# A change to a kernel

A Trainium2 kernel in raw Bass. Each change is traced through the code before it is run; then its result is given, and at the end why.

## The inputs

The reference program's inputs, by name, type and shape:

~~~text
x: float32 [625, 768]
src: int32 [20625]
dst: int32 [20625]
L0_gnn_W: float32 [768, 768]
L0_gnn_b: float32 [768]
L0_mix_W_qkv: float32 [768, 2304]
L0_mix_W_proj: float32 [768, 768]
L0_mix_b_proj: float32 [768]
L0_mix_proj_mat: float32 [266, 64]
L0_ffn_gate_w: float32 [768, 16]
L0_ffn_gate_b: float32 [16]
L0_ffn_fc1_w: float32 [16, 768, 1536]
L0_ffn_fc1_b: float32 [16, 1536]
L0_ffn_ln_w: float32 [16, 1536]
L0_ffn_ln_b: float32 [16, 1536]
L0_ffn_fc2_w: float32 [16, 1536, 768]
L0_ffn_fc2_b: float32 [16, 768]
~~~

## The kernel

This version passes the check below. Parts that the changes do not touch are left out, as marked.

~~~python
import math
from contextlib import ExitStack
import concourse.bass as bass
from concourse import mybir
F32 = mybir.dt.float32
F32R = mybir.dt.float32r
BF16 = mybir.dt.bfloat16
F16 = mybir.dt.float16
I32 = mybir.dt.int32
U32 = mybir.dt.uint32
ALU = mybir.AluOpType
ACT = mybir.ActivationFunctionType
AX = mybir.AxisListType
N, D = 625, 768
TP, NT = 125, 5
C = D // 128
EDGES = 20625
ET = EDGES // TP
HALF = 313
PACK = 4096
CHUNK, CHUNKS = 28, 5
LASTC = ET - CHUNK * CHUNKS
TILES = ET
RING = 4
H, HD, M = 12, 64, 266
MAIN = 256
TAIL = M - MAIN
TAILS = H * TAIL
MC = 112
LR = 96
E, F = 16, 1536
FC = F // 128
LN_EPS, FEAT_EPS = 1e-5, 1e-4
NEG = -1e9
TOPK = 3
SLOTS = 128
BLOCKS = NT + (E - 1) + (N * TOPK - (E - 1)) // SLOTS
TW = BLOCKS + 2
ROUND = 12582912.0
EXPERT, LAST_OF, NEW_BEFORE = range(3)
RMAX = bass.bass_isa.ReduceOp.max
AHEAD = [(0, 1, 2), (3, 4), (5,), (), (), ()]
TSPLIT = [(0, 320), (320, N)]
FIRST_TILES, PAUSE, STEPS_WITH_TILES = 18, 4, 90
HALVES = [("h", 0), ("h", 1), ("v", 0), ("v", 1), ("k", 0), ("k", 1), ("q", 0), ("q", 1)]
POOL_W1, POOL_W2 = 0, 3
def spread_tiles():
    counts, sent, owed, pause = [], FIRST_TILES, 0.0, 0
    per_step = (TILES - FIRST_TILES) / (STEPS_WITH_TILES - PAUSE * CHUNKS)
    for _ in range(96):
        n = 0
        if pause:
            pause -= 1
        else:
            owed += per_step
            while owed >= 1 and sent < TILES:
                n, sent, owed = n + 1, sent + 1, owed - 1
                if sent % CHUNK == 0:
                    pause = PAUSE
                    break
        counts.append(n)
    counts[-1] += TILES - sent
    return counts
STEP_TILES = spread_tiles()
def tiles_by(group):
    return FIRST_TILES + sum(STEP_TILES[:3 * group])
class Chain:
    def __init__(self, eng, sem, base=0):
        self.eng, self.sem, self.base, self.n = eng, sem, base, 0
    def __call__(self, ins):
        ins.then_inc(self.sem, 1)
        self.n += 1
        self.eng.wait_ge(self.sem, self.base + self.n)
def row(v):
    return v.rearrange("(a n) -> a n", a=1)
def rsqrt(dve, link, y, v, half, tmp):
    seed_i, v_i = y.bitcast(I32), v.bitcast(I32)
    link(dve.tensor_scalar(seed_i, v_i, 1, None, ALU.arith_shift_right))
    link(dve.tensor_scalar(seed_i, seed_i, -1.0, float(0x5F3759DF), ALU.mult, ALU.add))
    link(dve.tensor_scalar(half, v, -0.5, None, ALU.mult))
    for _ in range(3):
        if v.shape[-1] == 1:
            link(dve.scalar_tensor_tensor(out=tmp, in0=y, scalar=half, in1=y, op0=ALU.mult, op1=ALU.mult))
# ... lines 84 to 87 left out
def gps_kernel(nc, x, src, dst, gnn_w, gnn_b, w_qkv, w_proj, b_proj, proj_mat, gate_w, gate_b,
               fc1_w, fc1_b, ln_w, ln_b, fc2_w, fc2_b, out, xn2_dram, table_dram):
    ctx = ExitStack()
    with ctx:
        base0 = (nc.sbuf_base + 31) // 32 * 32
        def at(name, offset, shape, dt=F32):
            return nc.alloc_sbuf_tensor_at(name, shape, dt, offset=base0 + offset)
        KB6 = F * 4
        w1hi = at("w1hi", 0, [128, C, F], F32R)
        w1lo = at("w1lo", 6 * KB6, [128, C, F], F32R)
        w2hi = at("w2hi", 12 * KB6, [128, FC, D], F32R)
        w2lo = at("w2lo", 18 * KB6, [128, FC, D], F32R)
        w1raw = at("w1raw", 6 * KB6, [128, C, F])
        w2raw = at("w2raw", 18 * KB6, [128, FC, D])
        LOOP = 27 * KB6
        xg = at("xg", LOOP, [128, D])
        xthi = at("xthi", LOOP + 3072, [128, C, 128], F32R)
        xtlo = at("xtlo", LOOP + 6144, [128, C, 128], F32R)
        hid = at("hid", LOOP + 9216, [128, F])
        hthi = at("hthi", LOOP + 15360, [128, FC, 128], F32R)
        htlo = at("htlo", LOOP + 21504, [128, FC, 128], F32R)
        ysb = at("ysb", LOOP + 27648, [128, D])
        SMALL = LOOP + 30720 + 3104
# ... lines 111 to 149 left out
        def rt(name, shape, dt=F32):
            nonlocal r0
            size = 4 if dt != BF16 else 2
            t = at(name, r0, shape, dt)
            r0 += (math.prod(shape[1:]) * size + 31) // 32 * 32
            return t
# ... lines 156 to 185 left out
        def small(name, shape, dt=F32):
            nonlocal s0
            size = 2 if dt in (BF16, F16) else 4
            t = at(name, s0, shape, dt)
            s0 += (math.prod(shape[1:]) * size + 31) // 32 * 32
            return t
        assert SMALL >= 184320 + NT * D * 4
        ident = small("ident", [128, 128])
        lnwb = small("lnwb", [128, 2, E, FC])
        lnw, lnb = lnwb[:, 0, :, :], lnwb[:, 1, :, :]
        src_i = at("src_i", s0, [TP, 2, ET], I32)
        ef = at("ef", s0 + 1344, [TP, 3, ET])
# ... lines 198 to 228 left out
        bank = [ctx.enter_context(nc.psum_tensor(f"bank{b}", [128, 512], F32)) for b in range(8)]
        hid_ps = bank[0:3]
        tr_ps = bank[3:6]
        y_ps = bank[6:8]
        def sem(name):
            return ctx.enter_context(nc.semaphore(name))
        plan, uses, turn = {}, [0] * 8, 0
        def groups(keys, banks):
            nonlocal turn
            for key in keys:
                b = banks[turn % len(banks)]
                turn += 1
                uses[b] += 1
                plan[key] = (b, uses[b])
# ... lines 243 to 288 left out
        free = [sem(f"free{b}") for b in range(8)]
        def fill(pe, key):
            b, n = plan[key]
            if n > 1:
                pe.wait_ge(free[b], n - 1)
            return bank[b]
        def filled(last, key):
            last.then_inc(full[plan[key][0]], 1)
        def read(eng, key):
            b, n = plan[key]
            eng.wait_ge(full[b], n)
            return bank[b]
        def emptied(ins, key):
            ins.then_inc(free[plan[key][0]], 1)
        def sems(names):
            return [sem(n) for n in names.split()]
        ld_x = [sem(f"ld_x{i}") for i in range(NT)]
        ld_idx, ld_bias, ld_proj, ld_gate, ld_ln, ld_wp, ld_eb, ld_gb, ld_table = sems(
            "ld_idx ld_bias ld_proj ld_gate ld_ln ld_wp ld_eb ld_gb ld_table")
        st_x1, st_xn2, st_padrow, st_pad, st_slot = sems("st_x1 st_xn2 st_padrow st_pad st_slot")
        ld_w = {name: sem(f"ld_w_{name}") for name in "hvkq"}
        const_ok, route_const, sel_ok, dve_own, passed = sems("const_ok route_const sel_ok dve_own passed")
        iota_ok, norm_ok, xn_ok, xhi_ok, x_biased, oh_free, oh_ready, adj_full, adj_read, rounded, unpacked, adj_ok, h_scaled = sems(
            "iota_ok norm_ok xn_ok xhi_ok x_biased oh_free oh_ready adj_full adj_read rounded unpacked adj_ok h_scaled")
        half_hi, half_lo, vones_ok, sq_ok, sq_used, kmax_ok, kall_ok, kbias_ok, kexp_ok, k1_ok = sems(
            "half_hi half_lo vones_ok sq_ok sq_used kmax_ok kall_ok kbias_ok kexp_ok k1_ok")
        qbias_ok, q1_ok, q1t_used, bsplit_ok, bl_zero = sems("qbias_ok q1_ok q1t_used bsplit_ok bl_zero")
        x1_ok, xn2_ok, pad_ok, sc_ok, ex_ok, member_ok, slots_ok, btab_ok = sems(
            "x1_ok xn2_ok pad_ok sc_ok ex_ok member_ok slots_ok btab_ok")
        ld_w1 = [sem(f"ld_w1_{u}") for u in range(C)]
        ld_w2 = [sem(f"ld_w2_{u}") for u in range(C)]
        w1_hi, w2_hi, w1_lo, w2_lo, w1_lo_pool, w2_lo_pool, w1_used, w2_used = sems(
            "w1_hi w2_hi w1_lo w2_lo w1_lo_pool w2_lo_pool w1_used w2_used")
        gidx_ok, gathered, x_turned, xthi_ok, xtlo_ok = sems("gidx_ok gathered x_turned xthi_ok xtlo_ok")
        fc1_ok, gelu_ok, ln_own, ln_ok, h_turned, v_scaled, hthi_ok, htlo_ok = sems(
            "fc1_ok gelu_ok ln_own ln_ok h_turned v_scaled hthi_ok htlo_ok")
        fc2_ok, y_ok, sidx_ok, scattered = sems("fc2_ok y_ok sidx_ok scattered")
        def done(eng, key):
            b, n = plan[key]
            eng.wait_ge(full[b], n)
        def taken(eng, key):
            b, n = plan[key]
            eng.wait_ge(free[b], n)
        def turn_tokens(pe, name, rows, ready, per_tile, after=lambda n: None):
            for n, (kind, k) in enumerate(T8):
                ps = fill(pe, (name, kind, k))
                if kind == "c":
                    todo = [(k, i, i) for i in range(4)]
                else:
                    todo = [(c, 4, c - k) for c in range(k, min(C, k + 4))]
                for c, i, place in todo:
                    pe.wait_ge(ready, per_tile * (i + 1))
                    last = pe.transpose(ps[:, place * TP:(place + 1) * TP], rows[:, i, 128 * c:128 * c + 128], ident[0:TP, 0:TP])
                filled(last, (name, kind, k))
                after(n)
        def take_turned(act, name, to):
            for kind, k in T8:
                ps = read(act, (name, kind, k))
                if kind == "c":
                    ins = act.activation(to[:, k, 0:4 * TP], ps[:, 0:4 * TP], ACT.Copy)
                else:
                    n = min(C, k + 4) - k
                    ins = act.activation(to[:, k:k + n, 4 * TP:N],
                                         ps[:, 0:n * TP].rearrange("p (c t) -> p c t", t=TP), ACT.Copy)
                emptied(ins, (name, kind, k))
        def all_turned(eng, name):
            for kind, k in T8:
                taken(eng, (name, kind, k))
        def edge(plane, t):
            return ef[:, plane, bass.ds(t, 1)]
        def high_half(name, s):
            return {"h": hi_h[s], "v": (hi_v, hi_a)[s], "k": (hi_b, hi_a)[s], "q": (hi_b, hi_a)[s]}[name]
        def split_high(act, name, s):
            act.wait_ge(ld_w[name], 16)
            act.activation(high_half(name, s)[:, :, :], wraw[name][:, :, 384 * s:384 * s + 384], ACT.Copy).then_inc(half_hi, 1)
        def split_low(dve, name, s):
            dve.wait_ge(half_hi, HALVES.index((name, s)) + 1)
            dve.tensor_tensor(wlow[name][:, :, 384 * s:384 * s + 384], wraw[name][:, :, 384 * s:384 * s + 384],
                              high_half(name, s)[:, :, :].bitcast(F32), ALU.subtract).then_inc(half_lo, 1)
        def wait_half(pe, name, s):
            pe.wait_ge(half_lo, HALVES.index((name, s)) + 1)
        def unit(w, second, u):
            return w[:, 2 * u:2 * u + 2, :].rearrange("p c n -> p (c n)") if second else w[:, u, :]
        def split_hi(act, second, e, units):
            for u in units:
                act.wait_ge((ld_w2 if second else ld_w1)[u], 16 * e + 16)
                act.activation(unit(w2hi if second else w1hi, second, u), unit(w2raw if second else w1raw, second, u),
                               ACT.Copy).then_inc(w2_hi if second else w1_hi, 1)
        def pools(second, u):
            return u == (POOL_W2 if second else POOL_W1)
        def split_lo(eng, second, e, units):
            mine = eng.engine == mybir.EngineType.Pool
            low = (w2_lo_pool if mine else w2_lo) if second else (w1_lo_pool if mine else w1_lo)
            for u in units:
                if pools(second, u) == mine:
                    eng.wait_ge(w2_hi if second else w1_hi, C * e + u + 1)
                    eng.tensor_tensor(unit(w2lo if second else w1lo, second, u), unit(w2raw if second else w1raw, second, u),
                                      unit(w2hi if second else w1hi, second, u).bitcast(F32), ALU.subtract).then_inc(low, 1)
        def wait_split(pe, second, e, u):
            per_expert = len([v for v in range(C) if pools(second, v) == pools(second, u)])
            before = len([v for v in range(u) if pools(second, v) == pools(second, u)])
            if pools(second, u):
                pe.wait_ge(w2_lo_pool if second else w1_lo_pool, per_expert * e + before + 1)
            else:
                pe.wait_ge(w2_lo if second else w1_lo, per_expert * e + before + 1)
        def entry(eng, r, j, top):
            return eng.value_load(btab[0:1, r, bass.ds(j, 1)], min_val=0, max_val=top)
        def with_first(eng, j, do):
            with eng.If(entry(eng, LAST_OF, j, 1)):
                do(eng, False, entry(eng, EXPERT, j + 1, E - 1))
        def with_second(eng, j, do):
            with eng.If(entry(eng, NEW_BEFORE, j, 1)):
                do(eng, True, entry(eng, EXPERT, j - 1, E - 1))
        def high(*units):
            return lambda eng, second, e: split_hi(eng, second, e, units)
        def low(*units):
            return lambda eng, second, e: split_lo(eng, second, e, units)
        block = ctx.enter_context(nc.Block())
        @block.sync
        def _(sp):
# ... lines 409 to 426 left out
            fc1_units = fc1_w.rearrange("e (c p) n -> e p c n", c=C)
            fc2_units = fc2_w.rearrange("e (c p) n -> e p c n", c=FC)
            def load(second, e, u):
                if second:
                    sp.dma_start(w2raw[:, 2 * u:2 * u + 2, :], fc2_units[bass.ds(e, 1), :, 2 * u:2 * u + 2, :]
                                 .rearrange("a p c n -> (a p) c n")).then_inc(ld_w2[u], 16)
                else:
                    sp.dma_start(w1raw[:, u, :], fc1_units[bass.ds(e, 1), :, u, :]
                                 .rearrange("a p n -> (a p) n")).then_inc(ld_w1[u], 16)
            done(sp, ("kv", H - 1))
# ... lines 437 to 454 left out
            sp.wait_ge(btab_ok, 1)
            nb = sp.value_load(btab[0:1, LAST_OF, TW:TW + 1], min_val=NT + E - 1, max_val=BLOCKS)
            def load_first(j):
                with sp.If(entry(sp, LAST_OF, j, 1)):
                    e = entry(sp, EXPERT, j + 1, E - 1)
                    for u in range(C):
                        sp.wait_ge(w1_used, C * j + u + 1)
                        load(False, e, u)
            def load_second(j):
                with sp.If(entry(sp, NEW_BEFORE, j, 1)):
                    e = entry(sp, EXPERT, j - 1, E - 1)
                    for u in range(C):
                        sp.wait_ge(w2_used, C * j + u + 1)
                        load(True, e, u)
            with sp.Fori(1, nb) as j:
                load_second(j)
                load_first(j)
            load_second(nb)
            sp.wait_ge(st_x1, 16 * NT)
        @block.gpsimd
        def _(pool):
# ... lines 476 to 533 left out
            for b in range(3):
                if b:
                    pool.wait_ge(x_turned, b)
                    pool.wait_ge(gathered, 16 * b)
                pool.indirect_dma_start(out=xg[:, :], out_offset=None, in_=xn2_dram,
                                        in_offset=bass.IndirectOffsetOnAxis(ap=firstrow[:, b:b + 1].bitcast(U32), axis=0)
                                        ).then_inc(gathered, 16)
            split_lo(pool, True, 0, range(C))
            pool.wait_ge(slots_ok, 1)
            pool.wait_ge(st_pad, 16)
            for k in range(4):
                for i in range(NT):
                    pool.indirect_dma_start(
                        out=table_dram, out_offset=bass.IndirectOffsetOnAxis(ap=slot[:, k, i:i + 1], axis=0),
                        in_=pair[:, k, i, :], in_offset=None).then_inc(st_slot, 16)
            pool.wait_ge(ld_table, 16)
            def gather(b):
                pool.tensor_copy(gidx[:, 0:1], table[:, bass.ds(b, 1), 0]).then_inc(gidx_ok, 1)
                pool.wait_ge(gidx_ok, b - 2)
                pool.sem_inc(passed, 1)
                pool.indirect_dma_start(out=xg[:, :], out_offset=None, in_=xn2_dram,
                                        in_offset=bass.IndirectOffsetOnAxis(ap=gidx[:, 0:1], axis=0)).then_inc(gathered, 16)
            def take_slots(j):
                pool.tensor_copy(sidx[:, :], table[:, bass.ds(j - 1, 1), :].rearrange("p w a -> p (w a)")).then_inc(sidx_ok, 1)
            def scatter(j):
                pool.wait_ge(sidx_ok, j)
                pool.wait_ge(y_ok, j + 1)
                pool.sem_inc(passed, 1)
                pool.indirect_dma_start(out=out, out_offset=bass.IndirectOffsetOnAxis(ap=sidx[:, 0:1], axis=0),
                                        in_=ysb[:, :], in_offset=None, bounds_check=N - 1, oob_is_err=False,
                                        compute_op=ALU.add).then_inc(scattered, 16)
                pool.wait_ge(scattered, 16 * j)
            pool.wait_ge(btab_ok, 1)
            nb = pool.value_load(btab[0:1, LAST_OF, TW:TW + 1], min_val=NT + E - 1, max_val=BLOCKS)
            def low_beside_scale(j):
                def do(eng, second, e):
                    eng.wait_ge(h_turned, j)
                    split_lo(eng, second, e, (POOL_W2,))
                return do
            def low_beside_gelu(j):
                def do(eng, second, e):
                    eng.wait_ge(fc1_ok, 3 * j + 1)
                    split_lo(eng, second, e, (POOL_W1,))
                return do
            def beside_first(j):
                with_first(pool, j, low_beside_gelu(j))
                pool.wait_ge(x_turned, j + 2)
                pool.wait_ge(gathered, 16 * j + 32)
                gather(j + 2)
            with_second(pool, 1, low_beside_scale(1))
            take_slots(1)
            with pool.Fori(1, nb) as j:
                beside_first(j)
                with_second(pool, j + 1, low_beside_scale(j + 1))
                scatter(j)
                take_slots(j + 1)
            scatter(nb)
            pool.wait_ge(gathered, 16 * nb + 32)
        @block.vector
        def _(dve):
            link = Chain(dve, dve_own)
            def norm(rows, to, p, own):
                width = rows.shape[-1]
                step = 512 if width % 512 == 0 else 384
                parts = width // step
                for n in range(parts):
                    last = dve.bn_stats(st6[0:p, n, :], rows[:, n * step:(n + 1) * step])
                own(last)
                dve.sem_inc(passed, 1)
                own(dve.bn_aggr(mv[0:p, :], st6[0:p, 0:parts, :]))
                own(dve.tensor_scalar(rs[0:p, 0:1], mv[0:p, 1:2], LN_EPS, None, ALU.add))
                rsqrt(dve, own, rs[0:p, 3:4], rs[0:p, 0:1], rs[0:p, 1:2], rs[0:p, 2:3])
                return dve.tensor_scalar(to, rows, mv[0:p, 0:1], rs[0:p, 3:4], ALU.subtract, ALU.mult)
            dve.wait_ge(iota_ok, 1)
            dve.tensor_copy(iota_n[:, :], iota_i[:, :])
            dve.wait_ge(ld_idx, 32)
            dve.tensor_copy(ef[:, 0, :], src_i[:, 0, :])
            link(dve.tensor_copy(ef[:, 1, :], src_i[:, 1, :]))
# ... lines 612 to 637 left out
            def x_stats(i):
                dve.wait_ge(ld_x[i], 32)
                for n in range(2):
                    ins = dve.bn_stats(lnst[:, i, n, :], xs[:, i, 384 * n:384 * n + 384])
                return ins
            def x_lower(kind, k):
                dve.wait_ge(xhi_ok, T8.index((kind, k)) + 1)
                ps = bank[plan[("xt", kind, k)][0]]
                if kind == "c":
                    ins = dve.tensor_tensor(xlo[:, k, 0:4 * TP], ps[:, 0:4 * TP], xhi[:, k, 0:4 * TP].bitcast(F32), ALU.subtract)
                else:
                    n = min(C, k + 4) - k
                    ins = dve.tensor_tensor(xlo[:, k:k + n, 4 * TP:N], ps[:, 0:n * TP].rearrange("p (c t) -> p c t", t=TP),
                                            xhi[:, k:k + n, 4 * TP:N].bitcast(F32), ALU.subtract)
                emptied(ins, ("xt", kind, k))
# ... lines 653 to 655 left out
            link(last)
            dve.sem_inc(passed, 1)
            for i in range(NT):
                last = dve.bn_aggr(lnmv[:, i, :], lnst[:, i, :, :])
# ... lines 660 to 741 left out
            def q_bias(i, p):
                n = H * i + 2 * p
                for h in (2 * p, 2 * p + 1):
                    ps = read(dve, ("ddq", i, h))
                    last = dve.tensor_reduce(nbias[:, 3, H * i + h:H * i + h + 1], ps[0:TP, 0:M], AX.X, ALU.max, negate=True)
                link(last)
                dve.tensor_tensor(nbias[:, 3, n:n + 2], nbias[:, 3, n:n + 2], nbias[:, 1, n:n + 2],
                                  ALU.subtract).then_inc(qbias_ok, 1)
            def q_features(i):
                for h in range(H):
                    taken(dve, ("ddq", i, h))
                main = q1[i % 2][:, :, 0:MAIN]
                dve.tensor_scalar(main, main, FEAT_EPS, ratio, ALU.add, ALU.mult)
                dve.tensor_scalar(q1tail[:, i % 2, :, :], q1[i % 2][:, :, MAIN:M], FEAT_EPS, ratio,
                                  ALU.add, ALU.mult).then_inc(q1_ok, 1)
# ... lines 757 to 763 left out
                    if p == 4 and i + 1 < NT:
                        q_features(i + 1)
                    if p % 3 == 2:
                        g = p // 3
                        ps = read(dve, ("o", i, g))
                        sums = ps[0:TP, 0:6 * (HD + 1)].rearrange("p (h d) -> p h d", h=6)
                        link(dve.reciprocal(rden[:, g, :], sums[:, :, HD]))
                        emptied(dve.tensor_tensor(
                            ao[:, i, 384 * g:384 * g + 384].rearrange("p (h d) -> p h d", h=6), sums[:, :, 0:HD],
                            rden[:, g, :].unsqueeze(2).broadcast_to([TP, 6, HD]), ALU.mult), ("o", i, g))
            dve.wait_ge(ld_eb, 96)
            link(dve.tensor_copy(bh[:, :], bl[:, :]))
            link(dve.tensor_tensor(bl2[:, :], bl[:, :], bh[:, :], ALU.subtract))
            dve.tensor_copy(bsplit[0:E, :], bl[0:E, :])
            dve.tensor_copy(bsplit[32:32 + E, :], bl2[32:32 + E, :])
            link(dve.tensor_copy(bh[64:64 + E, :], bl2[64:64 + E, :]))
            link(dve.tensor_tensor(bl[64:64 + E, :], bl2[64:64 + E, :], bh[64:64 + E, :], ALU.subtract))
            dve.tensor_copy(bsplit[64:64 + E, :], bl[64:64 + E, :]).then_inc(bsplit_ok, 1)
            split_lo(dve, False, 0, range(C))
            for i in range(NT):
                for s in range(2):
                    ps = read(dve, ("pj", i, s))
                    part = xs[:, i, 384 * s:384 * s + 384]
                    last = dve.tensor_tensor(part, ps[0:TP, 0:384], part, ALU.add)
                    emptied(last, ("pj", i, s))
                taken(dve, ("pj", i, 1))
                dve.sem_inc(x1_ok, 1)
                norm(xs[:, i, :], xn2[:, i, :], TP, link).then_inc(xn2_ok, 1)
            def x_low(b):
                dve.wait_ge(xthi_ok, b + 1)
                dve.tensor_tensor(xtlo[:, 0:4, :].rearrange("p c t -> p (c t)"), tr_ps[0][:, :],
                                  xthi[:, 0:4, :].rearrange("p c t -> p (c t)").bitcast(F32), ALU.subtract)
                dve.tensor_tensor(xtlo[:, 4:6, :].rearrange("p c t -> p (c t)"), tr_ps[1][:, 0:256],
                                  xthi[:, 4:6, :].rearrange("p c t -> p (c t)").bitcast(F32), ALU.subtract).then_inc(xtlo_ok, 1)
            STEPS = 12
            def hidden_scale(j, e):
                dve.wait_ge(h_turned, j)
                for c in range(FC):
                    last = dve.tensor_scalar(hid[:, 128 * c:128 * c + 128], tr_ps[c // 4][:, 128 * (c % 4):128 * (c % 4) + 128],
                                             lnw[:, bass.ds(e, 1), c], lnb[:, bass.ds(e, 1), c], ALU.mult, ALU.add)
                last.then_inc(v_scaled, 1)
            def hidden_low(j):
                dve.wait_ge(hthi_ok, j)
                dve.tensor_tensor(htlo[:, :, :].rearrange("p c t -> p (c t)"), hid[:, :],
                                  hthi[:, :, :].rearrange("p c t -> p (c t)").bitcast(F32), ALU.subtract).then_inc(htlo_ok, 1)
            def normalise(j):
                dve.wait_ge(gelu_ok, 3 * j + 3)
                norm(hid[:, :], hid[:, :], 128, Chain(dve, ln_own, STEPS * j)).then_inc(ln_ok, 1)
            ps = read(dve, ("gate", 0))
            dve.wait_ge(ld_gb, 16)
            link(dve.tensor_tensor(sc[:, :, :], ps[0:TP, 0:NT * E].rearrange("p (i e) -> p i e", e=E),
                                   gateb[:, :].unsqueeze(1).broadcast_to([TP, NT, E]), ALU.add))
            dve.sem_inc(free[plan[("gate", 0)][0]], 1)
            link(dve.memset(sc[:, :, 0:1], NEG))
            link(dve.tensor_reduce(mx[:, :], sc[:, :, :], AX.X, ALU.max))
            dve.tensor_tensor(sc[:, :, :], sc[:, :, :], mx[:, :].unsqueeze(2).broadcast_to([TP, NT, E]),
                              ALU.subtract).then_inc(sc_ok, 1)
            dve.wait_ge(ex_ok, 1)
            link(dve.tensor_reduce(mx[:, :], sc[:, :, :], AX.X, ALU.add))
            link(dve.reciprocal(mx[:, :], mx[:, :]))
            link(dve.tensor_tensor(pr[:, :, :], sc[:, :, :], mx[:, :].unsqueeze(2).broadcast_to([TP, NT, E]), ALU.mult))
            x_low(0)
            mine = pr[:, :, :].unsqueeze(3).broadcast_to([TP, NT, E, E])
            other = pr[:, :, :].unsqueeze(2).broadcast_to([TP, NT, E, E])
            before = tri[0:TP, :, :].unsqueeze(1).broadcast_to([TP, NT, E, E])
            dve.tensor_tensor(cmp1[:, :, :, :], other, mine, ALU.is_gt)
            link(dve.tensor_tensor(cmp2[:, :, :, :], other, mine, ALU.is_equal))
            link(dve.tensor_tensor(cmp2[:, :, :, :], cmp2[:, :, :, :], before, ALU.mult))
            link(dve.tensor_tensor(cmp1[:, :, :, :], cmp1[:, :, :, :], cmp2[:, :, :, :], ALU.add))
            link(dve.tensor_reduce(rank[:, :, :], cmp1[:, :, :, :], AX.X, ALU.add))
            link(dve.tensor_scalar(member[:, :, :], rank[:, :, :], float(TOPK), None, ALU.is_lt))
            link(dve.tensor_tensor(comb[:, :, :], member[:, :, :], pr[:, :, :], ALU.mult))
            link(dve.tensor_scalar(comb[:, :, 0:1], comb[:, :, 0:1], 1.0, None, ALU.add))
            dve.memset(member[:, :, 0:1], 1.0).then_inc(member_ok, 1)
            ps = read(dve, ("cnt", 0))
            link(dve.tensor_scalar(nblk[:, :], ps[:, 0:E], 1.0 / SLOTS, (SLOTS - 1.0) / SLOTS - 0.5 + 0.5 / SLOTS,
                                   ALU.mult, ALU.add))
            dve.sem_inc(free[plan[("cnt", 0)][0]], 1)
            link(dve.tensor_scalar(nblk[:, :], nblk[:, :], ROUND, ROUND, ALU.add, ALU.subtract))
            link(dve.tensor_scalar(nblk[:, :], nblk[:, :], 1.0, None, ALU.max))
# ... lines 844 to 846 left out
            link(dve.tensor_copy(pos[:, :, :], ps[0:TP, 0:NT * E].rearrange("p (i e) -> p i e", e=E)))
            dve.sem_inc(free[plan[("pos", 0)][0]], 1)
            link(dve.tensor_scalar(quo[:, :, :], pos[:, :, :], 1.0 / SLOTS, -0.5 + 0.5 / SLOTS, ALU.mult, ALU.add))
            link(dve.tensor_scalar(quo[:, :, :], quo[:, :, :], ROUND, ROUND, ALU.add, ALU.subtract))
            link(dve.tensor_scalar(quo[:, :, :], quo[:, :, :], 1.0 - SLOTS * TW, None, ALU.mult))
            link(dve.scalar_tensor_tensor(out=pos[:, :, :], in0=pos[:, :, :], scalar=float(TW), in1=quo[:, :, :],
                                          op0=ALU.mult, op1=ALU.add))
            link(dve.tensor_tensor(pos[:, :, :], pos[:, :, :], base[0:TP, :].unsqueeze(1).broadcast_to([TP, NT, E]), ALU.add))
            dve.wait_ge(route_const, 2)
            wcol = pair[:, :, :, 1].bitcast(F32)
            for k in range(TOPK):
                dve.scalar_tensor_tensor(out=pick[:, 0, :, :], in0=rank[:, :, :], scalar=float(k), in1=pos[:, :, :],
                                         op0=ALU.is_equal, op1=ALU.mult)
                link(dve.scalar_tensor_tensor(out=pick[:, 1, :, :], in0=rank[:, :, :], scalar=float(k), in1=comb[:, :, :],
                                              op0=ALU.is_equal, op1=ALU.mult))
                dve.tensor_reduce(slotf[:, k, :], pick[:, 0, :, :], AX.X, ALU.add)
                link(dve.tensor_reduce(wcol[:, k, :], pick[:, 1, :, :], AX.X, ALU.add))
            dve.tensor_copy(wcol[:, TOPK, :], comb[:, :, 0])
            link(dve.tensor_copy(slotf[:, TOPK, :], pos[:, :, 0]))
            dve.tensor_copy(slot[:, :, :], slotf[:, :, :]).then_inc(slots_ok, 1)
            link(dve.tensor_copy(biota[:, :], biota_i[:, :]))
            link(dve.tensor_tensor(bcmp[:, :, :], base[:, :].unsqueeze(1).broadcast_to([128, TW, E]),
                                   biota[:, :].unsqueeze(2).broadcast_to([128, TW, E]), ALU.is_le))
            link(dve.tensor_reduce(bsum[:, :], bcmp[:, :, :], AX.X, ALU.add))
            dve.tensor_scalar(btab[:, EXPERT, 0:TW], bsum[:, :], -1.0, None, ALU.add)
            dve.tensor_tensor(btab[:, LAST_OF, 0:TW - 1], bsum[:, 1:TW], bsum[:, 0:TW - 1], ALU.subtract)
            dve.memset(btab[:, NEW_BEFORE, 0:2], 0)
            dve.tensor_tensor(btab[:, NEW_BEFORE, 2:TW], bsum[:, 1:TW - 1], bsum[:, 0:TW - 2], ALU.subtract)
            dve.tensor_tensor(btab[:, LAST_OF, TW:TW + 1], base[:, E - 1:E], nblk[:, E - 1:E], ALU.add).then_inc(btab_ok, 1)
            normalise(0)
            x_low(1)
            split_lo(dve, True, 0, range(C))
            taken(dve, ("lt", 0))
            dve.wait_ge(btab_ok, 1)
            nb = dve.value_load(btab[0:1, LAST_OF, TW:TW + 1], min_val=NT + E - 1, max_val=BLOCKS)
            with dve.Fori(1, nb) as j:
                hidden_scale(j, entry(dve, EXPERT, j - 1, E - 1))
                with_second(dve, j, low(4))
                hidden_low(j)
                with_second(dve, j, low(5))
                normalise(j)
                x_low(j + 1)
                with_first(dve, j, low(1, 2, 3, 4, 5))
                with_second(dve, j + 1, low(0, 1, 2))
            hidden_scale(nb, E - 1)
            with_second(dve, nb, low(4))
            hidden_low(nb)
            with_second(dve, nb, low(5))
        @block.scalar
        def _(act):
            for m in range(3):
                rows = min(MC, M - MC * m)
                for half in range(2):
                    act.dma_start(prow[0:rows, m, HD * half:HD * half + HD],
                                  proj_mat[MC * m:MC * m + rows, :]).then_inc(ld_proj, 16)
            for n, of in enumerate((ln_w, ln_b)):
                act.dma_start(lnrow[:, 2 * n:2 * n + 2, :],
                              of.rearrange("(t e) (c p) -> (e c) t p", t=2, c=FC)).then_inc(ld_ln, 16)
            ps = read(act, ("pt", 0))
            emptied(act.activation(projt[:, :], ps[:, 0:M], ACT.Copy), ("pt", 0))
            act.wait_ge(const_ok, 1)
            act.activation(xhi[:, :, N], xpad[:, :], ACT.Copy)
            split_high(act, "h", 0)
            act.wait_ge(norm_ok, 1)
            for i in range(NT):
                act.wait_ge(ld_x[i], 32)
                act.activation(xn[:, i, :], xs[:, i, :], ACT.Identity, scale=lnrs[:, 3, i:i + 1],
                               bias=lnrs[:, 4, i:i + 1]).then_inc(xn_ok, 1)
            for kind, k in T8:
                ps = read(act, ("xt", kind, k))
                if kind == "c":
                    act.activation(xhi[:, k, 0:4 * TP], ps[:, 0:4 * TP], ACT.Copy).then_inc(xhi_ok, 1)
                else:
                    n = min(C, k + 4) - k
                    act.activation(xhi[:, k:k + n, 4 * TP:N], ps[:, 0:n * TP].rearrange("p (c t) -> p c t", t=TP),
                                   ACT.Copy).then_inc(xhi_ok, 1)
            ps = read(act, ("lt", 0))
# ... lines 924 to 926 left out
            def counts(c):
# ... lines 928 to 935 left out
                act.wait_ge(adj_read, NT * c + NT)
                act.activation(pkh[:, :, :], pk[:, :, :], ACT.Copy, scale=1.0 / PACK, bias=-0.4375).then_inc(rounded, 1)
                act.wait_ge(rounded, 3 * c + 1)
                act.activation(pkh[:, :, :], pkh[:, :, :], ACT.Copy, bias=ROUND).then_inc(rounded, 1)
                act.wait_ge(rounded, 3 * c + 2)
                act.activation(pkh[:, :, :], pkh[:, :, :], ACT.Copy, bias=-ROUND).then_inc(rounded, 1)
            squares = [(n, name, of, o) for n, (name, of) in enumerate((("k", kt), ("q", qt))) for o in range(C)]
            def square(g):
                n, name, of, o = squares[g]
                taken(act, (name, o, 1))
                taken(act, (name, o, 0))
                if g >= 2:
                    act.wait_ge(sq_used, g - 1)
                act.activation(sq[:, g % 2, :], of[:, o, :], ACT.Square).then_inc(sq_ok, 1)
            def take_rows(name, i, s):
                ps = read(act, (name, i, s))
                if name == "h":
                    ins = act.activation(hrow[:, i, 384 * s:384 * s + 384], ps[0:TP, 0:384], ACT.Copy)
                else:
                    ins = act.activation(vext[:, i, 6 * s:6 * s + 6, 0:HD],
                                         ps[0:TP, 0:384].rearrange("p (h d) -> p h d", d=HD), ACT.Copy)
                emptied(ins, (name, i, s))
            def take_columns(name, o):
                for s, (a, b) in enumerate(TSPLIT):
                    ps = read(act, (name, o, s))
                    to = kt if name == "k" else qt
                    emptied(act.activation(to[:, o, a:b], ps[:, 0:b - a], ACT.Copy, scale=HD ** -0.25), (name, o, s))
            def counts_within(a, b):
                for c in range(CHUNKS + 1):
                    if a < min(CHUNK * c + CHUNK, TILES) <= b:
                        counts(c)
# ... lines 967 to 996 left out
            for i in range(NT):
                for h in range(H):
                    n = H * i + h
                    last = act.activation(kfeat[:, i, h, :], kfeat[:, i, h, :], ACT.Exp, bias=nbias[:, 2, n:n + 1])
                last.then_inc(kexp_ok, 1)
            def q_exp(i, p):
                for h in (2 * p, 2 * p + 1):
                    n = H * i + h
                    ps = read(act, ("ddq", i, h))
                    act.wait_ge(qbias_ok, H // 2 * i + p + 1)
                    emptied(act.activation(q1[i % 2][:, h, :], ps[0:TP, 0:M], ACT.Exp, bias=nbias[:, 3, n:n + 1]), ("ddq", i, h))
            def take_pair(i, p):
                ps = read(act, ("q1t", i, p))
                n = H // 2 * i + p
                if n >= 2:
                    act.wait_ge(q1t_used, n - 1)
                emptied(act.activation(q1t[:, n % 2, :, :], ps[:, 0:4 * TP].rearrange("p (m t) -> p m t", m=4), ACT.Copy),
                        ("q1t", i, p))
            def take_tail(i):
                ps = read(act, ("tail", i))
                if i >= 2:
                    done(act, ("o", i - 2, 1))
                emptied(act.activation(q1tt[:, i % 2, :], ps[0:TAILS, 0:TP], ACT.Copy), ("tail", i))
            for p in range(H // 2):
                q_exp(0, p)
            done(act, ("kv", H - 1))
            for i in range(NT):
                take_pair(i, 0)
                take_tail(i)
                if i >= 1:
                    done(act, ("tail", i - 1))
                    for p in range(H // 2):
                        done(act, ("q1t", i - 1, p))
                for p in range(H // 2):
                    if p + 1 < H // 2:
                        take_pair(i, p + 1)
                    for r in AHEAD[p] if i + 1 < NT else ():
                        q_exp(i + 1, r)
            take_turned(act, "at", aot)
            act.wait_ge(bsplit_ok, 1)
            act.wait_ge(st_padrow, 16)
            split_hi(act, False, 0, range(C))
            for i in range(NT):
                for s, n in ((0, 4), (1, 2)):
                    ps = read(act, ("x2", i, s))
                    emptied(act.activation(xn2t[:, 4 * s:4 * s + n, TP * i:TP * i + TP],
                                           ps[:, 0:n * TP].rearrange("p (c t) -> p c t", t=TP), ACT.Copy), ("x2", i, s))
            act.wait_ge(sc_ok, 1)
            act.activation(sc[:, :, :], sc[:, :, :], ACT.Exp).then_inc(ex_ok, 1)
            def hidden_high(j):
                act.wait_ge(v_scaled, j)
                act.activation(hthi[:, :, :].rearrange("p c t -> p (c t)"), hid[:, :], ACT.Copy).then_inc(hthi_ok, 1)
            def gelu(j):
                for n in range(3):
                    act.wait_ge(fc1_ok, 3 * j + n + 1)
                    act.activation(hid[:, 512 * n:512 * n + 512], hid_ps[n][:, :], ACT.Gelu).then_inc(gelu_ok, 1)
            def x_high(b):
                act.wait_ge(x_turned, b + 1)
                act.activation(xthi[:, 0:4, :].rearrange("p c t -> p (c t)"), tr_ps[0][:, :], ACT.Copy)
                act.activation(xthi[:, 4:6, :].rearrange("p c t -> p (c t)"), tr_ps[1][:, 0:256], ACT.Copy).then_inc(xthi_ok, 1)
            def weigh(j):
                act.wait_ge(fc2_ok, j)
                act.wait_ge(sidx_ok, j)
                act.activation(ysb[:, 0:384], y_ps[0][:, 0:384], ACT.Copy, scale=sidx[:, 1:2].bitcast(F32))
                act.activation(ysb[:, 384:768], y_ps[1][:, 0:384], ACT.Copy, scale=sidx[:, 1:2].bitcast(F32)).then_inc(y_ok, 1)
            act.sem_inc(y_ok, 1)
            x_high(0)
            split_hi(act, True, 0, range(C))
            gelu(0)
            x_high(1)
            act.wait_ge(btab_ok, 1)
            nb = act.value_load(btab[0:1, LAST_OF, TW:TW + 1], min_val=NT + E - 1, max_val=BLOCKS)
            with act.Fori(1, nb) as j:
                with_second(act, j, high(3, 4))
                hidden_high(j)
                with_second(act, j, high(5))
                with_first(act, j, high(0, 1, 2))
                act.wait_ge(htlo_ok, j)
                gelu(j)
                x_high(j + 1)
                with_first(act, j, high(3, 4, 5))
                with_second(act, j + 1, high(0, 1, 2))
                weigh(j)
            with_second(act, nb, high(3, 4))
            hidden_high(nb)
            with_second(act, nb, high(5))
            weigh(nb)
        @block.tensor
        def _(pe):
            pe.wait_ge(const_ok, 3)
            def count(a, b):
                for t in range(a, b):
                    c, k = divmod(t, CHUNK)
                    pe.wait_ge(oh_ready, t + 1)
                    ends = k == CHUNK - 1 or t == TILES - 1
                    for m in range(NT):
                        if k == 0 and c:
                            pe.wait_ge(adj_read, NT * (c - 1) + m + 1)
                        last = pe.matmul(bank[m][0:TP, 0:HALF], ohs[:, t % RING, TP * m:TP * m + TP],
                                         ohd[:, t % RING, 0:HALF], start=k == 0, stop=ends)
                    last.then_inc(adj_full if ends else oh_free, 1)
            count(0, 4)
            pe.wait_ge(ld_proj, 96)
            ps = fill(pe, ("pt", 0))
            for m in range(3):
                rows = min(MC, M - MC * m)
                last = pe.transpose(ps[:, MC * m:MC * m + rows], prow[0:rows, m, :], ident[0:rows, 0:rows])
            filled(last, ("pt", 0))
            turn_tokens(pe, "xt", xn, xn_ok, 1, lambda n: count(4 + n, 5 + n) if n < 6 else None)
            pe.wait_ge(ld_ln, 32)
            ps = fill(pe, ("lt", 0))
            for m in range(4):
                last = pe.transpose(ps[:, LR * m:LR * m + LR], lnrow[:, m, :], ident[0:LR, 0:LR])
            filled(last, ("lt", 0))
            count(10, FIRST_TILES)
            all_turned(pe, "xt")
            def half_squares(g):
                name, o = ("sqk", "sqq")[g // C], g % C
                ps = fill(pe, (name, 0)) if o == 0 else bank[plan[(name, 0)][0]]
                pe.wait_ge(sq_ok, g + 1)
# ... lines 1117 to 1119 left out
                if o == C - 1:
                    filled(last, (name, 0))
                    done(pe, (name, 0))
                    pe.sem_inc(sq_used, 1)
                else:
                    last.then_inc(sq_used, 1)
            def beside(group, part):
                n = 3 * group + part
                if n < len(STEP_TILES):
                    a = FIRST_TILES + sum(STEP_TILES[:n])
                    count(a, a + STEP_TILES[n])
# ... lines 1131 to 1162 left out
            def degrees(tiles):
                for o in tiles:
                    ps = fill(pe, ("deg", 0)) if o == 0 else bank[plan[("deg", 0)][0]]
                    for b in range(NT):
                        last = pe.matmul(ps[0:TP, o:o + 1], adj[:, b, TP * o:TP * o + TP], ones[0:TP, :],
                                         start=b == 0, stop=b == NT - 1)
                    if o == NT - 1:
                        filled(last, ("deg", 0))
# ... lines 1171 to 1181 left out
            def project(name, of, i, h):
                ps = fill(pe, (name, i, h))
                r = HD * (h % 2)
                filled(pe.matmul(ps[0:TP, 0:M], of[r:r + HD, h // 2, TP * i:TP * i + TP], projt[r:r + HD, :],
                                 start=True, stop=True), (name, i, h))
# ... lines 1187 to 1217 left out
            def turn_pair(i, p):
                ps = fill(pe, ("q1t", i, p))
                for k in range(4):
                    last = pe.transpose(ps[:, TP * k:TP * k + TP], q1[i % 2][:, 2 * p + k // 2, 128 * (k % 2):128 * (k % 2) + 128],
                                        ident[0:TP, 0:TP])
                filled(last, ("q1t", i, p))
            def attend(i, p):
# ... lines 1225 to 1236 left out
                if p % 3 == 2:
                    filled(last, ("o", i, g))
                    done(pe, ("o", i, g))
                    pe.sem_inc(q1t_used, 1)
                else:
                    last.then_inc(q1t_used, 1)
# ... lines 1243 to 1268 left out
            def project_out(i):
                for s in range(2):
                    ps = fill(pe, ("pj", i, s))
                    for c in range(C):
                        last = pe.matmul(ps[0:TP, 0:384], aot[:, c, TP * i:TP * i + TP], wp[:, c, 384 * s:384 * s + 384],
                                         start=c == 0, stop=c == C - 1)
                    filled(last, ("pj", i, s))
            def turn_xn2(i):
                for s, n in ((0, 4), (1, 2)):
                    ps = fill(pe, ("x2", i, s))
                    pe.wait_ge(xn2_ok, i + 1)
                    for c in range(n):
                        last = pe.transpose(ps[:, c * TP:c * TP + TP], xn2[:, i, 128 * (4 * s + c):128 * (4 * s + c) + 128], ident[0:TP, 0:TP])
                    filled(last, ("x2", i, s))
            def gate(i):
                ps = fill(pe, ("gate", 0)) if i == 0 else bank[plan[("gate", 0)][0]]
                for s in range(2):
                    taken(pe, ("x2", i, s))
                for c in range(C):
                    last = pe.matmul(ps[0:TP, E * i:E * i + E], xn2t[:, c, TP * i:TP * i + TP], gatew[:, c, :],
                                     start=c == 0, stop=c == C - 1)
                if i == NT - 1:
                    filled(last, ("gate", 0))
# ... lines 1292 to 1299 left out
            def turn_x(b):
                pe.wait_ge(gathered, 16 * b + 16)
                for c in range(C):
                    last = pe.transpose(tr_ps[c // 4][:, 128 * (c % 4):128 * (c % 4) + 128], xg[:, 128 * c:128 * c + 128], ident[:, :])
                last.then_inc(x_turned, 1)
            def turn_h(j):
                pe.wait_ge(ln_ok, j)
                for c in range(FC):
                    last = pe.transpose(tr_ps[c // 4][:, 128 * (c % 4):128 * (c % 4) + 128], hid[:, 128 * c:128 * c + 128], ident[:, :])
                last.then_inc(h_turned, 1)
            def bias(ps, e, a, b):
                return pe.matmul(ps, selw[:, bass.ds(e, 1), :].rearrange("p a t -> p (a t)"), bsplit[:, a:b],
                                 start=False, stop=True)
            def fc1(j, e, halfway=lambda: None):
                pe.wait_ge(xtlo_ok, j + 1)
                for c in range(C):
                    if c == C // 2:
                        halfway()
                    wait_split(pe, False, e, c)
                    for k, (a, w) in enumerate(((xthi, w1hi), (xthi, w1lo), (xtlo, w1hi))):
                        for n in range(3):
                            last = pe.matmul(hid_ps[n][:, :], a[:, c, :], w[:, c, 512 * n:512 * n + 512],
                                             start=c == 0 and k == 0, stop=False)
                    last.then_inc(w1_used, 1)
                for n in range(3):
                    bias(hid_ps[n][:, :], e, 512 * n, 512 * n + 512).then_inc(fc1_ok, 1)
            def fc2(j, e):
                pe.wait_ge(htlo_ok, j)
                for c in range(FC):
                    if c % 2 == 0:
                        wait_split(pe, True, e, c // 2)
                    for k, (a, w) in enumerate(((hthi, w2hi), (hthi, w2lo), (htlo, w2hi))):
                        for s in range(2):
                            last = pe.matmul(y_ps[s][:, 0:384], a[:, c, :], w[:, c, 384 * s:384 * s + 384],
                                             start=c == 0 and k == 0, stop=False)
                    if c % 2:
                        last.then_inc(w2_used, 1)
                bias(y_ps[0][:, 0:384], e, F, F + 384)
                bias(y_ps[1][:, 0:384], e, F + 384, F + D).then_inc(fc2_ok, 1)
            pe.sem_inc(w2_used, 2 * C)
            def places():
                pe.wait_ge(member_ok, 1)
                ps = fill(pe, ("cnt", 0))
                for i in range(NT):
                    last = pe.matmul(ps[:, 0:E], onesb[:, :], member[:, i, :], start=i == 0, stop=i == NT - 1)
                filled(last, ("cnt", 0))
                ps = fill(pe, ("pos", 0))
                for i in range(NT):
                    for b in range(i + 1):
                        last = pe.matmul(ps[0:TP, E * i:E * i + E], (prefix if b == i else onesb)[:, 0:TP], member[:, b, :],
                                         start=b == 0, stop=b == i)
                filled(last, ("pos", 0))
            for b in range(8):
                pe.wait_ge(free[b], uses[b] - (b == plan[("cnt", 0)][0]) - (b == plan[("pos", 0)][0]))
            turn_x(0)
            pe.wait_ge(sel_ok, 4)
            fc1(0, 0, places)
            turn_x(1)
            taken(pe, ("cnt", 0))
            taken(pe, ("pos", 0))
            pe.wait_ge(btab_ok, 1)
            nb = pe.value_load(btab[0:1, LAST_OF, TW:TW + 1], min_val=NT + E - 1, max_val=BLOCKS)
            with pe.Fori(1, nb) as j:
                e_before = entry(pe, EXPERT, j - 1, E - 1)
                e = entry(pe, EXPERT, j, E - 1)
                pe.wait_ge(xtlo_ok, j + 1)
                turn_h(j)
                fc1(j, e)
                pe.wait_ge(v_scaled, j)
                turn_x(j + 1)
                pe.wait_ge(y_ok, j)
                fc2(j, e_before)
            pe.wait_ge(xtlo_ok, nb + 1)
            turn_h(nb)
            pe.wait_ge(y_ok, nb)
            fc2(nb, E - 1)
_INS = ["x", "src", "dst", "L0_gnn_W", "L0_gnn_b", "L0_mix_W_qkv", "L0_mix_W_proj", "L0_mix_b_proj",
        "L0_mix_proj_mat", "L0_ffn_gate_w", "L0_ffn_gate_b", "L0_ffn_fc1_w", "L0_ffn_fc1_b", "L0_ffn_ln_w",
        "L0_ffn_ln_b", "L0_ffn_fc2_w", "L0_ffn_fc2_b"]
def kernel(**inputs):
    import numpy as np
    import concourse.bacc as bacc
    from concourse.bass_utils import run_bass_kernel_spmd
    nc = bacc.Bacc("TRN2", target_bir_lowering=False, num_devices=1)
    arrays, args = {}, []
    for name in _INS:
        a = np.ascontiguousarray(inputs[name])
        arrays[f"in_{name}"] = a
        args.append(nc.dram_tensor(f"in_{name}", a.shape, mybir.dt.from_np(a.dtype), kind="ExternalInput").ap())
    out = nc.dram_tensor("out", (N, D), F32, kind="ExternalOutput").ap()
    xn2_dram = nc.dram_tensor("xn2_dram", (N + 1, D), F32, kind="Internal").ap()
    table_dram = nc.dram_tensor("table_dram", (128 * TW, 2), I32, kind="Internal").ap()
    gps_kernel(nc, *args, out, xn2_dram, table_dram)
    r = run_bass_kernel_spmd(nc, [arrays], core_ids=[0])
    return r.results[0]["out"]
~~~

## The check

Each version is built for the chip and then run in the instruction-level simulator with its race detector on. The run must end, and the outputs must be finite and agree with the reference within bounds. A version can fail by a data race, a semaphore race, a deadlock, NaN or inf, wrong values, a read of memory that it has not written, or a refusal by the build. The simulator fills memory that was never written with NaN and refuses most reads of bytes that still belong to an earlier tile.

## Change 1, to the kernel above

~~~diff
--- before.py
+++ after.py
@@ -44,6 +44,7 @@
 FIRST_TILES, PAUSE, STEPS_WITH_TILES = 18, 4, 90
 HALVES = [("h", 0), ("h", 1), ("v", 0), ("v", 1), ("k", 0), ("k", 1), ("q", 0), ("q", 1)]
 POOL_W1, POOL_W2 = 0, 3
+SCALE_BY_ACT = 6
 def spread_tiles():
     counts, sent, owed, pause = [], FIRST_TILES, 0.0, 0
     per_step = (TILES - FIRST_TILES) / (STEPS_WITH_TILES - PAUSE * CHUNKS)
@@ -322,6 +323,7 @@
         gidx_ok, gathered, x_turned, xthi_ok, xtlo_ok = sems("gidx_ok gathered x_turned xthi_ok xtlo_ok")
         fc1_ok, gelu_ok, ln_own, ln_ok, h_turned, v_scaled, hthi_ok, htlo_ok = sems(
             "fc1_ok gelu_ok ln_own ln_ok h_turned v_scaled hthi_ok htlo_ok")
+        v_scaled_act, scale_turn, norm_turn = sems("v_scaled_act scale_turn norm_turn")
         fc2_ok, y_ok, sidx_ok, scattered = sems("fc2_ok y_ok sidx_ok scattered")
         def done(eng, key):
             b, n = plan[key]
@@ -567,12 +569,12 @@
             nb = pool.value_load(btab[0:1, LAST_OF, TW:TW + 1], min_val=NT + E - 1, max_val=BLOCKS)
             def low_beside_scale(j):
                 def do(eng, second, e):
-                    eng.wait_ge(h_turned, j)
+                    eng.wait_ge(scale_turn, j)
                     split_lo(eng, second, e, (POOL_W2,))
                 return do
             def low_beside_gelu(j):
                 def do(eng, second, e):
-                    eng.wait_ge(fc1_ok, 3 * j + 1)
+                    eng.wait_ge(norm_turn, j)
                     split_lo(eng, second, e, (POOL_W1,))
                 return do
             def beside_first(j):
@@ -797,8 +799,9 @@
                                   xthi[:, 4:6, :].rearrange("p c t -> p (c t)").bitcast(F32), ALU.subtract).then_inc(xtlo_ok, 1)
             STEPS = 12
             def hidden_scale(j, e):
+                dve.sem_inc(scale_turn, 1)
                 dve.wait_ge(h_turned, j)
-                for c in range(FC):
+                for c in range(SCALE_BY_ACT):
                     last = dve.tensor_scalar(hid[:, 128 * c:128 * c + 128], tr_ps[c // 4][:, 128 * (c % 4):128 * (c % 4) + 128],
                                              lnw[:, bass.ds(e, 1), c], lnb[:, bass.ds(e, 1), c], ALU.mult, ALU.add)
                 last.then_inc(v_scaled, 1)
@@ -884,6 +887,7 @@
                 with_second(dve, j, low(4))
                 hidden_low(j)
                 with_second(dve, j, low(5))
+                dve.sem_inc(norm_turn, 1)
                 normalise(j)
                 x_low(j + 1)
                 with_first(dve, j, low(1, 2, 3, 4, 5))
@@ -1043,8 +1047,15 @@
                                            ps[:, 0:n * TP].rearrange("p (c t) -> p c t", t=TP), ACT.Copy), ("x2", i, s))
             act.wait_ge(sc_ok, 1)
             act.activation(sc[:, :, :], sc[:, :, :], ACT.Exp).then_inc(ex_ok, 1)
+            def hidden_scale(j, e):
+                act.wait_ge(h_turned, j)
+                for c in range(SCALE_BY_ACT, FC):
+                    last = act.activation(hid[:, 128 * c:128 * c + 128], tr_ps[c // 4][:, 128 * (c % 4):128 * (c % 4) + 128],
+                                          ACT.Identity, scale=lnw[:, bass.ds(e, 1), c], bias=lnb[:, bass.ds(e, 1), c])
+                last.then_inc(v_scaled_act, 1)
             def hidden_high(j):
                 act.wait_ge(v_scaled, j)
+                act.wait_ge(v_scaled_act, j)
                 act.activation(hthi[:, :, :].rearrange("p c t -> p (c t)"), hid[:, :], ACT.Copy).then_inc(hthi_ok, 1)
             def gelu(j):
                 for n in range(3):
@@ -1067,6 +1078,7 @@
             act.wait_ge(btab_ok, 1)
             nb = act.value_load(btab[0:1, LAST_OF, TW:TW + 1], min_val=NT + E - 1, max_val=BLOCKS)
             with act.Fori(1, nb) as j:
+                hidden_scale(j, entry(act, EXPERT, j - 1, E - 1))
                 with_second(act, j, high(3, 4))
                 hidden_high(j)
                 with_second(act, j, high(5))
@@ -1077,6 +1089,7 @@
                 with_first(act, j, high(3, 4, 5))
                 with_second(act, j + 1, high(0, 1, 2))
                 weigh(j)
+            hidden_scale(nb, E - 1)
             with_second(act, nb, high(3, 4))
             hidden_high(nb)
             with_second(act, nb, high(5))
@@ -1366,6 +1379,7 @@
                 turn_h(j)
                 fc1(j, e)
                 pe.wait_ge(v_scaled, j)
+                pe.wait_ge(v_scaled_act, j)
                 turn_x(j + 1)
                 pe.wait_ge(y_ok, j)
                 fc2(j, e_before)
~~~

### Trace

1. The diff, in order:
- `SCALE_BY_ACT = 6` is a new split point.
- Three semaphores are new: `v_scaled_act`, `scale_turn`, `norm_turn`.
- Pool's `low_beside_scale` waits on `scale_turn` instead of `h_turned`; `low_beside_gelu` waits on `norm_turn` instead of `fc1_ok`.
- DVE's `hidden_scale` increments `scale_turn` first, then does c = 0..5.
- The DVE loop increments `norm_turn` before `normalise(j)`.
- ACT gains `hidden_scale` for c = 6..11, reading `tr_ps`, `lnw`, `lnb` and writing `hid`. It is called at the loop top and once for `nb`.
- `hidden_high` and PE's wait before `turn_x(j + 1)` also wait on `v_scaled_act`.

2. Does Pool's W2 split lose an order that `h_turned` gave? `w2raw` and `w2lo` share offset `18 * KB6`, so unit 3 is split in place. `split_lo` still waits `w2_hi >= C * e + 4`. That increment follows ACT's wait on `ld_w2[3]`, and the load follows `sp.wait_ge(w2_used, C * j + u + 1)`. Old readers, load, high part and low part stay chained, so `h_turned` was not carrying the data order.

3. The same for W1 unit 0. `w1_hi >= C * e + 1` stands behind `ld_w1[0]`, which stands behind `w1_used >= C * j + 1` from `fc1(j)`. `gather(j + 2)` keeps its own waits on `x_turned` and `gathered`. Dropping `fc1_ok` removes no needed edge.

4. Are the counts of the turn semaphores right? DVE calls `hidden_scale` for j = 1..nb-1 in the loop and for nb after it, so `scale_turn` ends at nb. Pool asks for 1 before its loop and for 2..nb inside it. `norm_turn` reaches 1..nb-1, and Pool asks for j in that range, only when `LAST_OF` is set. Each has one incrementing engine and no clear, so no foreign increment can meet a wait.

5. Can Pool's new waits close a cycle? For j = 1, `scale_turn` comes once DVE enters its loop; its earlier work needs `btab_ok`, `fc1(0)` and the expert 0 splits. For a middle j = 7, `norm_turn` 7 needs `hidden_low(7)` and possibly `low(5)`, thus ACT's `high(5)`. Pool's unit 3 work for `with_second(7)` was done in its trip 6, after `scale_turn` 7, which DVE gives before waiting for anything in trip 7. `scale_turn` 8 needs DVE's trip 7 to end: `normalise(7)`, `x_low(8)` and the low splits. `x_low(8)` needs the gather issued in Pool's trip 6, not `scatter(7)`. No edge returns to the Pool wait.

6. Can ACT's new `wait_ge(h_turned, j)` at the loop top deadlock? `turn_h(j)` needs `ln_ok >= j`, `xtlo_ok >= j + 1` and PE finished with `fc2(j - 1)`. ACT supplied `gelu(j - 1)`, `x_high(j)` and the weight highs in trip j-1 or earlier. `weigh(j - 1)` already waited for `fc2_ok`. The delayed `high(3, 4)` of trip j serves `fc2(j)`, which follows `turn_h(j)`. At nb, PE runs `turn_h(nb)` before `fc2(nb)`, so the tail also advances.

7. Who wrote `lnw` and `lnb` before ACT reads them? The writer, near `ps = read(act, ("lt", 0))`, is left out. PE waits on every `free[b]` before `turn_x(0)`, and ACT later waits on `x_turned` and `h_turned`. DVE names the same completion by `taken(dve, ("lt", 0))`. If that release covers the write, as DVE's use indicates, ACT inherits it. `btab` is covered by ACT's wait on `btab_ok`.

8. Operands: each scale and bias is a [128, 1] fp32 column picked by `bass.ds(e, 1)`. The Trainium skill's page "ScalarE: Activation LUTs" gives `func(scale * in + bias)` with per-partition operands, and PSUM reads are legal for ACT. The [128, 128] shapes match. It does not say whether a register offset is refused there; DVE uses the same columns.

9. `hid`: DVE writes columns 0..767 and ACT 768..1535, which are disjoint. Both follow `h_turned`, hence PE's last read and the normalised writes. `hidden_high` waits for both halves. `hidden_low` reads all columns after `hthi_ok`, and the next Gelu waits `htlo_ok`. The SBUF side closes.

10. PE against the new PSUM reader: `turn_x(j + 1)` writes `tr_ps[0]` and `tr_ps[1]` only after `v_scaled` and `v_scaled_act` reach j. `turn_h(j + 1)` is later on PE. The write after read closes.

11. Do the two readers stay in separate banks? `tr_ps = bank[3:6]` and the bank index is `c // 4`. DVE's c = 0..3 read bank 3 and c = 4, 5 read bank 4, columns 0..255. ACT's c = 6, 7 give `6 // 4 = 1`, so they read bank 4, columns 256..511; c = 8..11 read bank 5. Bank 4 is therefore shared on all four quadrants.

12. Does anything order those reads? DVE has `dve.wait_ge(h_turned, j)` and ACT has `act.wait_ge(h_turned, j)`: one release opens both. `v_scaled` and `v_scaled_act` are raised only after each half, and neither scaling waits for the other's. ACT starts on bank 4 while DVE usually starts on bank 3, but ACT may still be in `weigh(j - 1)` or loading its table entry when `h_turned` arrives. DVE could then reach c = 4 together with ACT's c = 6. Order of opening is luck of timing.

13. Do disjoint columns excuse it? The skill's page "PSUM — Partial Sum Buffer" counts ScalarE and VectorE reads of one bank and quadrant in the same cycle as a collision, even at disjoint columns, with wrong data returned. Elsewhere the printed readers are ordered: `x_low` waits `xthi_ok`, and `q_exp` waits `qbias_ok` before reading what `q_bias` read. The new pair has no such edge, at any j from 1 to nb.

14. Weighing: semaphore counts, deadlock paths, `hid` and the weight buffers close. The remaining fault is the unordered pair on bank 4, DVE c = 4, 5 against ACT c = 6, 7. It is unordered on every schedule, while actual overlap depends on timing. If the detector treats two reads of one bank as harmless, or judges only real overlap, the version could pass with correct values. The forecast is a PSUM bank conflict in the first loop trip that the detector examines.

Verdict before the run: it fails with a data race (chance of passing: 40 in 100).

### Result

The version failed with a data race.

~~~text
PsumBankConflict: PSUM bank conflict (core 0): DVE READ(bank4) and the earlier Activation READ(bank4) both use PSUM bank 4, partitions 0-31, and nothing orders them: the earlier instruction is Activation instruction #391 and engine DVE is only synchronized with Activation instructions through #389.
Prior Instruction I-3546 : ACT Activation out=[dt.float32@hid_58_set+896:[[1536, 128], [1, 128]]] in=[dt.float32@bank4_set+384:[[512, 128], [1, 128]], dt.float32@lnwb_135_set:R[Activation_tmp_3538][[384, 128], [12, 1]], dt.float32@lnwb_135_set:R[Activation_tmp_3544][[384, 128], [12, 1]], 0] func=ActivationFunctionType.Identity 
Current Instruction I-2303 : DVE TensorScalarPtr out=[dt.float32@hid_58_set+512:[[1536, 128], [1, 128]]] in=[dt.float32@bank4_set:[[512, 128], [1, 128]], dt.float32@lnwb_135_set:R[DVE_tmp_2308][[384, 128], [12, 1]], dt.float32@lnwb_135_set:R[DVE_tmp_2314][[384, 128], [12, 1]]] op0=AluOpType.mult reverse0=False op1=AluOpType.add reverse1=False apply_transpose=False is_tensor_scalar_addr=False is_scalar_tensor_tensor=False is_tensor_tensor_scan=False negate_second_output=False 
~~~

## Trying a fix

Steps 11 to 13 found this fault. The message pairs ACT's c = 7 read (`bank4_set+384`, instruction #391) with DVE's c = 4 read (`bank4_set`), while DVE is synchronized through #389. A split at 8 gives DVE banks 3 and 4, ACT bank 5, without new waits.

~~~diff
--- before.py
+++ after.py
@@ -45,5 +45,5 @@
 HALVES = [("h", 0), ("h", 1), ("v", 0), ("v", 1), ("k", 0), ("k", 1), ("q", 0), ("q", 1)]
 POOL_W1, POOL_W2 = 0, 3
-SCALE_BY_ACT = 6
+SCALE_BY_ACT = 8
 def spread_tiles():
     counts, sent, owed, pause = [], FIRST_TILES, 0.0, 0
~~~

Both loops take the new bound, so each of the 12 blocks is scaled once and no bank has two scaling readers. PE still waits for `v_scaled` and `v_scaled_act` before `turn_x(j + 1)`, and `hidden_high` for both halves. Counts and waits stay as they were. What remains is a fault hidden behind the first: a cycle through ACT's new wait, or the left-out write of `lnwb`. Steps 6 and 7 make both unlikely. Chance of passing: 90 in 100.

The patched version passed the check.

The pass confirms that the split at 8 removes the conflict and that the added waits do not deadlock in the simulator; the patched version was not run on a chip. The patch cures the fault and adds no order. It gives up part of the shift: ACT scales four pieces instead of six, DVE eight. A split at 4, the other bank boundary, would also separate the readers.

## Why change 1 failed

The deciding rule comes from "PSUM — Partial Sum Buffer" in the Trainium skill: two engines' accesses to one bank and quadrant must be ordered, even reads of disjoint columns. Before the change DVE alone scaled all twelve pieces, and `hidden_high` followed through `v_scaled`. By that page a chip run would go wrong whenever the reads overlap: `PSUM_COLLISION` and mostly wrong data for the colliding readers. How often they would overlap was not measured.

The trace in hindsight. Steps 11 and 12 decided it.

Step 4 is false in "Pool asks for 1 before its loop and for 2..nb inside it". `dve.memset(btab[:, NEW_BEFORE, 0:2], 0)` keeps the request for 1 from ever running, and those for 2..nb run only where `NEW_BEFORE` is set. The balance it argued still holds.

Step 7 rested on the left-out writer of `lnw` and `lnb`, taken from DVE's `taken(dve, ("lt", 0))`.

The result settles step 14's doubt: the checker rejects two unordered reads of one bank. The patched version's pass also answers, for the build and the simulator, step 8's question about the register-held scale and bias columns on ACT.

To carry over. When a loop over PSUM pieces is split between DVE and ACT behind one shared wait, compute the bank of each piece on both sides of the cut. The cut must fall on a bank boundary, or a semaphore must order the two engines, even for reads of disjoint columns in the same quadrant of 32 partitions.
